# A change to a kernel

A Trainium2 kernel in raw Bass. Each change is traced through the code before it is run; then its result is given, and at the end why.

## The inputs

From the reference program:

~~~python
kernel_name = 'mk_xattn_ffn_d2_seqx_r4_1f1418'
~~~

The reference program's inputs, by name, type and shape:

~~~text
x: float32 [8, 256, 512]
ctx_2048: float32 [8, 256, 512]
mask_BxS2_ff1: float32 [8, 256]
L0_xattn_Wq: float32 [512, 512]
L0_xattn_bq: float32 [512]
L0_xattn_Wk: float32 [512, 512]
L0_xattn_bk: float32 [512]
L0_xattn_Wv: float32 [512, 512]
L0_xattn_bv: float32 [512]
L0_xattn_Wqf: float32 [64, 32]
L0_xattn_Wkf: float32 [64, 32]
L0_xattn_Wo: float32 [512, 512]
L0_xattn_bo: float32 [512]
L0_ffn_w_gate: float32 [1664, 512]
L0_ffn_w_up: float32 [1664, 512]
L0_ffn_w_down: float32 [512, 1664]
L1_xattn_wq: float32 [512, 2048]
L1_xattn_wk: float32 [512, 512]
L1_xattn_wv: float32 [512, 512]
L1_xattn_wo: float32 [2048, 512]
L1_xattn_wk_ctx: float32 [512, 512]
L1_xattn_wv_ctx: float32 [512, 512]
L1_xattn_q_norm_w: float32 [128]
L1_xattn_k_norm_w: float32 [128]
L1_ffn_gate_w: float32 [2048, 512]
L1_ffn_gate_b: float32 [2048]
L1_ffn_val_w: float32 [2048, 512]
L1_ffn_val_b: float32 [2048]
L1_ffn_out_w: float32 [512, 2048]
L1_ffn_out_b: float32 [512]
~~~

## The kernel

This version passes the check below. Parts that the changes do not touch are left out, as marked.

~~~python
# ... lines 1 to 4 stand in the diff
F32R = mybir.dt.float32r
BF16 = mybir.dt.bfloat16
ALU = mybir.AluOpType
ACT = mybir.ActivationFunctionType
AX = mybir.AxisListType
P = 128
B, S, D = 8, 256, 512
TB = S // P
NT = B * TB
KC = D // P
H0, HD0, FD = 16, 32, 64
PAIRS = H0 // 2
HW = HD0 + 1
# ... lines 18 to 23 stand in the diff
def f32(ap):
    return ap.bitcast(F32)
def flat(t3):
    return t3[:, :, :].rearrange("p a b -> p (a b)")
# ... lines 28 to 35 left out
class Tensors:
    def __init__(self, nc, ctx, phase):
        self.nc, self.ctx, self.phase, self.semaphores = nc, ctx, phase, []
    def sb(self, name, shape, dt=F32):
        return self.ctx.enter_context(self.nc.sbuf_tensor(f"{self.phase}_{name}", shape, dt))
    def pair(self, name, shape):
        return self.sb(name + "_hi", shape, F32R), self.sb(name + "_lo", shape, F32R)
    def ps(self, name, shape, dt=F32):
        return self.ctx.enter_context(self.nc.psum_tensor(f"{self.phase}_{name}", shape, dt))
    def sem(self, name):
        self.semaphores.append(self.nc.alloc_semaphore(f"{self.phase}_{name}"))
        return self.semaphores[-1]
    def sems(self, prefix, names):
        return {n: self.sem(f"{prefix}_{n}") for n in names.split()}
def end_phase(nc, t):
    nc.clear_and_free_semaphores(t.semaphores)
# ... lines 52 to 58 stand in the diff
    NST = 4
    stage = t.sb("stage", [P, NST, 2 * D])
# ... lines 61 to 67 left out
    x_ln = t.sb("x_ln", [P, TB, D])
    x_res = t.sb("x_res", [P, TB, D])
# ... lines 70 to 74 left out
    xn = t.sb("xn", [P, TB, D])
# ... lines 76 to 83 left out
    rden = t.sb("rden", [P, TB, H0])
# ... lines 85 to 90 stand in the diff
    loaded = t.sems("loaded", "const feat x ctx res mask " + " ".join(f"stage{i}" for i in range(NST)))
    init_done, half_ready, feat_zero = t.sem("init_done"), t.sem("half_ready"), t.sem("feat_zero")
    split_hi, split_lo = t.sem("split_hi"), t.sem("split_lo")
    ln_stats, ln_mom, ln_var, ln_rstd, xn_ready = (t.sem(n) for n in ("ln_stats", "ln_mom", "ln_var", "ln_rstd", "xn_ready"))
    den_done, rden_done, res_ready, stored = (t.sem(n) for n in ("den_done", "rden_done", "res_ready", "stored"))
    weights = [(d["WkT"], wk), (d["WqT"], wq), (d["WvT"], wv), (d["WoT"], wo)]
    NCH = 2 * len(weights)
    ready = {"k": 2, "q": 4, "v": 6, "o": 8}
    x_b = d["x"].rearrange("(b t p) n -> b p t n", p=P, t=TB)
    xw_b = d["xw"].rearrange("(b t p) n -> b p t n", p=P, t=TB)
# ... lines 101 to 108 stand in the diff
        return k < B, k > 0, k + 1 < B
    with nc.Block() as block:
        @block.sync
        def _(sp):
            sp.dma_start(x_ln[:, :, :], x_b[0]).then_inc(loaded["x"], 16)
            sp.dma_start(ctx_raw[:, :, :], d["ctxT"][0]).then_inc(loaded["ctx"], 16)
            for c in range(NCH):
# ... lines 116 to 127 left out
                src = weights[c // 2][0][:, (c % 2) * 2 * D:(c % 2 + 1) * 2 * D]
# ... lines 129 to 134 stand in the diff
                    sp.wait_ge(done["ctx"], b + 1)
                    sp.dma_start(ctx_raw[:, :, :], d["ctxT"][b + 1]).then_inc(loaded["ctx"], 16)
                    sp.wait_ge(done["kf"], 2 * (b + 1))
                    sp.dma_start(mask_b[:, :], d["mask"][b + 1]).then_inc(loaded["mask"], 16)
                if back:
                    sp.wait_ge(done["y"], b)
                    sp.dma_start(xw_b[b - 1], y[:, :, :]).then_inc(stored, 16)
# ... lines 142 to 147 stand in the diff
            def transposes(ps, rows):
# ... lines 149 to 186 left out
            def turn(b, k):
                front, back, _ = parts(k)
                if front:
# ... lines 190 to 195 stand in the diff
                        pe.wait_ge(done["qfb"], b)
# ... lines 197 to 243 left out
        def _(act):
# ... lines 245 to 256 left out
            def turn(b, k):
                front, back, prep = parts(k)
                if back:
# ... lines 260 to 262 left out
                    for h in range(2):
                        src = per_bank(area[2])[64 * h:64 * h + 64].rearrange("p k (r c) -> p k r c", r=4)
# ... lines 265 to 268 left out
                if front:
# ... lines 270 to 278 left out
                        act.wait_ge(full["kf1"], b)
# ... lines 280 to 285 stand in the diff
                    act.wait_ge(full["qT"], b + 1)
# ... lines 287 to 291 left out
                if back:
                    act.wait_ge(full["oT"], b)
# ... lines 294 to 299 stand in the diff
                    act.wait_ge(full["qfa"], b + 1)
# ... lines 301 to 305 left out
            run(act, turn)
# ... lines 307 to 312 stand in the diff
            def rstd_of(b):
                pool.wait_ge(ln_mom, b + 1)
                pool.tensor_tensor(var[:, :], moments[:, :, 1], eps[:, :], ALU.add).then_inc(ln_var, 1)
# ... lines 316 to 329 left out
            def turn(b, k):
                front, _, prep = parts(k)
                if prep:
                    rstd_of(b + 1)
                    ctx_lo(b + 1)
                if front:
                    res_bias(b)
            run(pool, turn)
        @block.vector
        def _(dve):
# ... lines 340 to 368 left out
            def lo_part(step, dst, ps, n):
                dve.wait_ge(hi[step], n)
# ... lines 371 to 376 stand in the diff
                        for c in range(ready["k"], NCH):
                            weight_lo(c)
                if back:
                    for tt in range(TB):
                        heads = per_bank(area[2 + tt]).rearrange("p k (h c) -> p k h c", c=HW)
                        dve.wait_ge(full[f"o{tt}"], b)
                        if tt == 0 and k > 1:
                            dve.wait_ge(full["oT"], b - 1)
                        dve.tensor_scalar(den[:, tt, :].rearrange("p (k h) -> p k h", k=2), heads[:, :, :, HD0], 1e-8, None, ALU.add).then_inc(den_done, 1)
                        dve.wait_ge(den_done, 2 * b + tt - 1)
                        dve.reciprocal(rden[:, tt, :], den[:, tt, :]).then_inc(rden_done, 1)
                        dve.wait_ge(rden_done, 2 * b + tt - 1)
                        dve.tensor_tensor(o_rows[:, tt, :].rearrange("p (k h e) -> p k h e", k=2, e=HD0), heads[:, :, :, 0:HD0],
                                          rden[:, tt, :].rearrange("p (k h) -> p k h", k=2).unsqueeze(3).broadcast_to([P, 2, 8, HD0]),
# ... lines 391 to 396 stand in the diff
                    dve.wait_ge(loaded["mask"], 16 * (b + 1))
                    if back:
                        dve.wait_ge(full["kv"], b)
                    for tt, a in ((0, 3), (1, 1)):
                        dve.wait_ge(full[f"kf{tt}"], b + 1)
# ... lines 402 to 407 stand in the diff
                    if k > 1:
# ... lines 409 to 414 stand in the diff
                        ins = dve.tensor_tensor(v[:, tt, :, 0:HD0], area[0][:, tt * D:tt * D + D].rearrange("p (h e) -> p h e", e=HD0),
                                                bv[:, :].rearrange("p (h e) -> p h e", e=HD0), ALU.add)
# ... lines 417 to 440 stand in the diff
    half, eps, magic = (consts[:, i:i + 1] for i in range(3))
    carrier = t.sb("carrier", [P, 1])
    if biased:
        gate_b, up_b, down_b = t.sb("gate_b", [P, width]), t.sb("up_b", [P, width]), t.sb("down_b", [P, D])
    x_ln, x_res, xn, xq_f = (t.sb(n, [P, D]) for n in ("x_ln", "x_res", "xn", "xq_f"))
    xq = t.sb("xq", [P, D], BF16)
    xqT = t.sb("xqT", [P, KC, P], BF16)
# ... lines 448 to 450 left out
    gate, h = t.sb("gate", [P, width]), t.sb("h", [P, width])
    up = t.sb("up", [P, width]) if biased else None
    h_max, h_top, h_step, h_inv, h_dq = t.sb("h_max", [P, 2]), *(t.sb(n, [P, 1]) for n in ("h_top", "h_step", "h_inv", "h_dq"))
    hq = t.sb("hq", [P, width], BF16)
    hqT = t.sb("hqT", [P, HC, P], BF16)
    y = t.sb("y", [P, D])
    if not biased:
        y_stats, y_moments, y_var, y_rstd = t.sb("y_stats", [P, 6]), t.sb("y_moments", [P, 2]), t.sb("y_var", [P, 1]), t.sb("y_rstd", [P, 1])
# ... lines 459 to 477 stand in the diff
        with eng.Fori(3, NT - 2) as n:
            tile(n, 3)
        for n in range(NT - 2, NT + (1 if biased else 2)):
            tile(n, n)
    def parts(k):
        return k < NT, 1 <= k <= NT, not biased and k >= 2, k + 1 < NT, k + 2 < NT
# ... lines 484 to 500 stand in the diff
                    sp.wait_ge(ln["xn"], n + 2)
                    sp.dma_start(x_ln[:, :], x_t[n + 2]).then_inc(loaded["x"], 16)
                if late:
                    sp.wait_ge(done["ynT"], n - 1)
                    sp.dma_start(d["xnT"][n - 2], ynT[:, :, :]).then_inc(storedT, 16)
                if mid:
                    sp.wait_ge(done["y"], n)
                    sp.dma_start(out_t[n - 1], y[:, :]).then_inc(stored, 16)
                if front:
                    sp.dma_start(x_res[:, :], x_t[n]).then_inc(loaded["res"], 16)
            run(sp, tile)
            sp.wait_ge(stored, 16 * NT)
            if not biased:
# ... lines 514 to 526 stand in the diff
                for c in range(KC):
                    mm = pe.transpose(area[2][:, :].bitcast(BF16)[:, c * P:c * P + P], xq[:, c * P:c * P + P], ident_b[:, :])
                mm.then_inc(full["xqT"], 1)
            x_T(0)
            def tile(n, k):
# ... lines 532 to 539 stand in the diff
                        for w, a, name in ((w_gate, 0, "gate"), (w_up, 1, "up")):
                            if a == 1 and half_no == 0 and k > 0:
                                pe.wait_ge(done["up"], 2 * n)
                                if k > 1:
# ... lines 544 to 549 stand in the diff
                                    mm = pe.matmul(area[2 * half_no + a][:, q * 512:q * 512 + Q4], xqT[:, c, :],
# ... lines 551 to 564 left out
                if late:
                    pe.wait_ge(lny["yn"], n - 1)
                    if front:
                        pe.wait_ge(done["up"], 2 * n + 2)
                    else:
                        pe.wait_ge(done["ynT"], n - 2)
                    for c in range(KC):
                        mm = pe.transpose(area[3][:, c * P:c * P + P], yn[:, c * P:c * P + P], ident[:, :])
# ... lines 573 to 579 stand in the diff
                    else:
# ... lines 581 to 587 left out
        def halves(ps):
            return ps[:, :].rearrange("p (k c) -> p k c", k=2)[:, :, 0:Q4]
        def hid(tensor, half_no):
# ... lines 591 to 604 stand in the diff
                act.wait_ge(ln["inv"], n + 1)
                if k > 0:
                    act.wait_ge(ln["xq"], n)
                act.activation(xq_f[:, :], xn[:, :], ACT.Identity, bias=magic, scale=x_inv[:, :]).then_inc(ln["xq_f"], 1)
            def evict_xT(n):
                act.wait_ge(full["xqT"], n + 1)
# ... lines 611 to 614 left out
            def tile(n, k):
                front, mid, late, next_x, prep = parts(k)
# ... lines 617 to 642 left out
                if front:
                    act.wait_ge(hs["inv"], n + 1)
                    for half_no in range(2):
                        act.activation(hid(h, half_no), hid(h, half_no), ACT.Identity, bias=magic, scale=h_inv[:, :]).then_inc(hs["hq_f"], 1)
# ... lines 647 to 649 left out
        @block.gpsimd
# ... lines 651 to 658 stand in the diff
                pool.wait_ge(chain["var"], n)
                pool.tensor_tensor(r[:, :], v[:, :], half, ALU.pow).then_inc(chain["rstd"], 1)
            def round_x(n, k):
                pool.wait_ge(ln["xq_f"], n + 1)
                if k > 0:
                    pool.wait_ge(full["xqT"], n)
# ... lines 665 to 670 left out
            def tile(n, k):
                front, mid, late, _, prep = parts(k)
# ... lines 673 to 681 left out
                if front:
                    for half_no in range(2):
# ... lines 684 to 686 left out
                        pool.tensor_tensor(hid(hq, half_no), hid(h, half_no), magic.unsqueeze(2).broadcast_to([P, 2, Q4]),
                                           ALU.subtract).then_inc(hs["hq"], 1)
                if prep:
                    round_x(n + 2, 2)
                if mid and not biased:
                    rstd_of(lny, y_moments, y_var, y_rstd, n)
# ... lines 693 to 715 stand in the diff
                dve.memset(carrier[:, :], 0.0)
                dve.bn_aggr(mom[:, :], st[:, :]).then_inc(chain["mom"], 1)
            def normalise(chain, dst, src, mom, r, n):
                dve.wait_ge(chain["rstd"], n)
                dve.tensor_scalar(dst[:, :], src[:, :], mom[:, 0:1], r[:, :], ALU.subtract, ALU.mult)\
                   .then_inc(chain["xn" if chain is ln else "yn"], 1)
# ... lines 722 to 724 left out
            def x_scale(n, k):
# ... lines 726 to 729 left out
                dve.tensor_reduce(x_max[:, :], xn[:, :], AX.X, ALU.max, apply_absolute_value=True).then_inc(ln["max"], 1)
                dve.wait_ge(ln["max"], n + 1)
                if k > 0:
                    dve.wait_ge(ln["dq"], n)
                dve.tensor_scalar(x_step[:, :], x_max[:, :], Q_EPS, 1.0 / 127.0, ALU.max, ALU.mult).then_inc(ln["step"], 1)
                dve.wait_ge(ln["step"], n + 1)
# ... lines 736 to 742 stand in the diff
            x_moments(1)
            x_scale(1, 1)
            def gate_up_biased(n, half_no, k):
                if half_no == 0:
                    dve.wait_ge(ln["dq"], n + 1)
                    if k > 0:
                        dve.wait_ge(hs["prod"], 2 * n)
                dve.wait_ge(full["gate"], 2 * n + half_no + 1)
                dve.scalar_tensor_tensor(out=hid(gate, half_no), in0=halves(area[2 * half_no]), scalar=x_dq[:, 0:1],
                                         in1=hid(gate_b, half_no), op0=ALU.mult, op1=ALU.add).then_inc(done["gate"], 1)
                dve.wait_ge(full["up"], 2 * n + half_no + 1)
                dve.scalar_tensor_tensor(out=hid(up, half_no), in0=halves(area[2 * half_no + 1]), scalar=x_dq[:, 1:2],
                                         in1=hid(up_b, half_no), op0=ALU.mult, op1=ALU.add).then_inc(done["up"], 1)
# ... lines 756 to 766 left out
            def tile(n, k):
                front, mid, late, next_x, prep = parts(k)
# ... lines 769 to 811 left out
                if front:
                    dve.tensor_tensor(h_dq[:, :], h_step[:, :], w_scale[:, 2:3], ALU.mult).then_inc(hs["dq"], 1)
                if prep:
# ... lines 815 to 821 stand in the diff
    def keys_of(tt):
# ... lines 823 to 829 stand in the diff
    cos, sin = t.sb("cos", [P, TB, HD1]), t.sb("sin", [P, TB, HD1])
    q_cos, q_sin, k_cos, k_sin = (t.sb(n, [P, TB, HD1]) for n in ("q_cos", "q_sin", "k_cos", "k_sin"))
    consts = t.sb("consts", [P, 2 + 2 * HG])
# ... lines 833 to 845 left out
    v = t.pair("v", [P, KB, HD1])
    s_max, n_bias, p_sum, p_inv = (t.sb(n, [P, 4, 2]) for n in ("s_max", "n_bias", "p_sum", "p_inv"))
    probs = t.sb("probs", [P, 4, 2, KB * P])
# ... lines 849 to 855 stand in the diff
    lo_half, hi_half = slice(0, 512), slice(512, 1024)
    qT_ps = [pD[:, lo_half], pD[:, hi_half]]
# ... lines 858 to 861 left out
    wo_ps = [pA[:, hi_half], pC[:, hi_half]]
    full = t.sems("full", "q qT0 qT1 kv kv_ctx keysT s pT o wo")
    hi = t.sems("hi", "qT keysT v pT oT xn ctx w")
    done = t.sems("done", "q qT kv kv_ctx keysT s pT o wo xn ctx")
    w_lo = t.sem("w_lo")
    loaded = t.sems("loaded", "const xn ctx res wq wkv wo")
    init_done, tables, rope_w = t.sem("init_done"), t.sem("tables"), t.sem("rope_w")
    lk = t.sems("lk", "sqq ssq sseq scq qa qb sqk ssk ssek rk ka krot max bias psum pinv p ysum")
    stored = t.sem("stored")
    src_b = src.rearrange("(b t p) n -> b p t n", p=P, t=TB)
    dst_b = dst.rearrange("(b t p) n -> b p t n", p=P, t=TB)
# ... lines 873 to 888 left out
    with nc.Block() as block:
        @block.sync
        def _(sp):
# ... lines 892 to 898 left out
            for name, dst_c in (("qw", q_w), ("kw", k_w)):
                w = row_bcast(d[name], HD1)
                sp.dma_start(dst_c[:, 0, :], w).then_inc(loaded["const"], 16)
                sp.dma_start(dst_c[:, 1, 0:64], w[:, 64:128]).then_inc(loaded["const"], 16)
                sp.dma_start(dst_c[:, 1, 64:128], w[:, 0:64]).then_inc(loaded["const"], 16)
# ... lines 904 to 936 stand in the diff
            def query(tt, n, w_group):
                if tt == 0:
                    pe.wait_ge(done["xn"], n + 1)
                    pe.wait_ge(w_lo, w_group)
# ... lines 941 to 983 left out
            def turn(g, b, n, pos):
                first, last = pos == "first", pos == "last"
# ... lines 986 to 1025 left out
                values(1, n)
# ... lines 1027 to 1032 stand in the diff
        def _(act):
            act.wait_ge(loaded["const"], 16 * 10)
# ... lines 1035 to 1071 left out
            def exps(u, n, first):
# ... lines 1073 to 1076 left out
                for j in range(2):
                    h = 2 * (u % 2) + j
                    ins = act.activation(probs[:, u, j, 0:kb * P], s_area[u][:, j * 512:j * 512 + kb * P], ACT.Exp,
                                         bias=n_bias[:, u, j:j + 1], scale=q_scale[:, u // 2, h:h + 1],
                                         accum_out=p_sum[:, u, j:j + 1])
# ... lines 1082 to 1091 left out
            def turn(g, b, n, pos):
                first, last = pos == "first", pos == "last"
                for tt in range(TB):
                    act.wait_ge(full[f"qT{tt}"], n + 1)
                    act.copy(qT[0][:, :, tt * P:tt * P + P], qT_ps[tt].rearrange("p (h q) -> p h q", h=HG)).then_inc(hi["qT"], 1)
                kv_part("kv", 0, n, first)
                if not last:
                    xn_hi(n + 2)
                if pos == "end":
                    weights_hi("wq", g + 2)
                kv_part("kv_ctx", 1, n, first)
                if pos == "end":
                    weights_hi("wkv", g + 2)
                act.wait_ge(full["keysT"], n + 1)
                act.copy(flat(keysT[0]), keysT_ps).then_inc(hi["keysT"], 1)
                if pos == "start":
                    weights_hi("wo", g + 1)
# ... lines 1109 to 1114 stand in the diff
                    probsT_hi(u, n)
# ... lines 1116 to 1126 stand in the diff
            for i, (out, table, w) in enumerate(((q_cos, cos, q_w[:, 0, :]), (q_sin, sin, q_w[:, 1, :]),
# ... lines 1128 to 1157 left out
            def turn(g, b, n, pos):
                last = pos == "last"
                if pos != "first":
                    pool.wait_ge(done["s"], 4 * n)
                q_pow(2 * n + 1, 0)
                q_pow(2 * n + 2, 1)
                k_norm(0, n)
                if not last:
                    xn_lo(n + 2)
                k_norm(1, n)
                if not last:
                    q_row(2 * n + 3, 0)
                    ctx_lo(n + 2)
                    q_row(2 * n + 4, 1)
            turns(pool, turn)
        @block.vector
        def _(dve):
            def weight_lo(which, k):
                dve.wait_ge(hi["w"], k)
                pair_t, raw = {"wq": (wq, flat(raw_wq)), "wkv": (wkv, raw_wkv[:, 0, :, :].rearrange("p a b -> p (a b)")),
# ... lines 1178 to 1248 left out
            def oT_lo(tt, n):
                lo_of([oT[z][:, :, tt * P:tt * P + P] for z in range(2)], o_ps[tt].rearrange("p (h q) -> p h q", h=HG),
                      hi["oT"], 2 * n + tt + 1, done["o"])
            def residual(tt, n, first):
# ... lines 1253 to 1263 stand in the diff
                kv_part(0, "kv", n, first)
# ... lines 1265 to 1270 stand in the diff
                if not first:
                    residual(1, n - 1, False)
# ... lines 1273 to 1278 stand in the diff
                row_max(1, n)
                row_max(2, n)
                normalise(0, n)
                row_max(3, n)
                normalise(1, n)
                normalise(2, n)
                probsT_lo(0, n)
                normalise(3, n)
                probsT_lo(1, n)
                probsT_lo(2, n)
                probsT_lo(3, n)
                oT_lo(0, n)
# ... lines 1291 to 1314 stand in the diff
    f = np.float32
    L = {}
# ... lines 1317 to 1321 left out
    for n in "qk":
        L[f"b{n}"] = a[f"L0_xattn_b{n}"].reshape(KC, P).T
# ... lines 1324 to 1335 stand in the diff
    for name, k, v in (("wkv", "wk", "wv"), ("wkv_ctx", "wk_ctx", "wv_ctx")):
        L[name] = np.stack([tiled(np.concatenate([x, y], 1), KC)
                            for x, y in zip(groups(a[f"L1_xattn_{k}"], HD1), groups(a[f"L1_xattn_{v}"], HD1))])
    L["wo"] = np.stack([tiled(w, HG) for w in a["L1_xattn_wo"].reshape(G1, HG * HD1, D)])
# ... lines 1340 to 1349 left out
    for name, arr in L.items():
        arr = np.ascontiguousarray(arr)
# ... lines 1352 to 1357 stand in the diff
    r = run(nc, [arrays], core_ids=[0])
    return r.results[0]["out_0"].reshape(B, S, D)
~~~

## The check

Each version is built for the chip and then run in the instruction-level simulator with its race detector on. The run must end, and the outputs must be finite and agree with the reference within bounds. A version can fail by a data race, a semaphore race, a deadlock, NaN or inf, wrong values, a read of memory that it has not written, or a refusal by the build. The simulator fills memory that was never written with NaN and refuses most reads of bytes that still belong to an earlier tile.

## Change 1, to the kernel above

~~~diff
--- before.py
+++ after.py
@@ -1,4 +1,5 @@
 from contextlib import ExitStack
+import numpy as np
 import concourse.bass as bass
 from concourse import mybir
 F32 = mybir.dt.float32
@@ -18,6 +19,7 @@
 H1, G1, HD1 = 16, 4, 128
 HG = H1 // G1
 I0, I1 = 1664, 2048
+TWC0, TWC1 = B // 2, B
 LN_EPS, RMS_EPS, Q_EPS = 1e-5, 1e-6, 1e-5
 MAGIC = 1.5 * 2.0 ** 23
 NEG = -1.0e30
@@ -52,7 +54,62 @@
     nc.all_engine_barrier()
 def row_bcast(vec, n):
     return vec.rearrange("(a n) -> a n", a=1).broadcast_to([P, n])
-def linear_attention_phase(nc, d, stack):
+class TernaryWeights:
+    def __init__(self, t, raw_dram, out_dram, w_scale):
+        self.raw_dram, self.out_dram, self.w_scale = raw_dram, out_dram, w_scale
+        self.chunks, self.width = raw_dram.shape[0], raw_dram.shape[3]
+        self.raw = t.sb("tw_raw", [P, 3, self.width])
+        self.out = t.sb("tw_out", [P, 3, self.width], BF16)
+        self.below = t.sb("tw_below", [P, self.width], BF16)
+        self.part, self.total = t.sb("tw_part", [P, 3]), t.sb("tw_total", [P, 3])
+        self.thr = t.sb("tw_thr", [P, 2, 3])
+        self.ones = t.sb("tw_ones", [P, P])
+        self.loaded, self.abs_done, self.summed, self.full, self.scaled, self.below_done, self.ternary, self.stored, self.ones_set = (
+            t.sem("tw_" + n) for n in "loaded abs_done summed full scaled below_done ternary stored ones_set".split())
+    def load(self, sp, c):
+        sp.dma_start(self.raw[:, :, :], self.raw_dram[c]).then_inc(self.loaded, 16)
+    def store(self, sp, c):
+        sp.dma_start(self.out_dram[c], self.out[:, :, :]).then_inc(self.stored, 16)
+    def abs_sum(self, act, c, j, first):
+        if j == 0:
+            act.wait_ge(self.loaded, 16 * (c + 1))
+            if not first:
+                act.wait_ge(self.summed, c)
+        if j or not first:
+            act.wait_ge(self.abs_done, 3 * c + j)
+        act.activation(self.below[:, :], self.raw[:, j, :], ACT.Abs, accum_out=self.part[:, j:j + 1]).then_inc(self.abs_done, 1)
+    def add_up(self, dve, c, first):
+        dve.wait_ge(self.abs_done, 3 * (c + 1))
+        if first:
+            dve.tensor_copy(self.total[:, :], self.part[:, :]).then_inc(self.summed, 1)
+        else:
+            dve.wait_ge(self.summed, c)
+            dve.tensor_tensor(self.total[:, :], self.total[:, :], self.part[:, :], ALU.add).then_inc(self.summed, 1)
+    def sum_partitions(self, pe, ps):
+        pe.wait_ge(self.ones_set, 1)
+        pe.wait_ge(self.summed, self.chunks)
+        pe.matmul(ps[:, 0:3], self.ones[:, :], self.total[:, :], start=True, stop=True).then_inc(self.full, 1)
+        pe.wait_ge(self.scaled, 1)
+    def thresholds(self, dve, ps):
+        dve.wait_ge(self.full, 1)
+        dve.tensor_scalar(self.w_scale[:, :], ps[:, 0:3], 1.0 / (P * self.chunks * self.width), Q_EPS, ALU.mult, ALU.max).then_inc(self.scaled, 1)
+        dve.wait_ge(self.scaled, 1)
+        for i, sign in enumerate((0.5, -0.5)):
+            dve.tensor_scalar(self.thr[:, i, :], self.w_scale[:, :], sign, None, ALU.mult).then_inc(self.scaled, 1)
+    def ternarise(self, dve, c, j, first):
+        if j == 0:
+            dve.wait_ge(self.loaded, 16 * (self.chunks + c + 1))
+            if first:
+                dve.wait_ge(self.scaled, 3)
+            else:
+                dve.wait_ge(self.stored, 16 * c)
+        if j or not first:
+            dve.wait_ge(self.ternary, 3 * c + j)
+        dve.tensor_scalar(self.below[:, :], self.raw[:, j, :], self.thr[:, 1, j:j + 1], None, ALU.is_lt).then_inc(self.below_done, 1)
+        dve.wait_ge(self.below_done, 3 * c + j + 1)
+        dve.scalar_tensor_tensor(out=self.out[:, j, :], in0=self.raw[:, j, :], scalar=self.thr[:, 0, j:j + 1], in1=self.below[:, :],
+                                 op0=ALU.is_gt, op1=ALU.subtract).then_inc(self.ternary, 1)
+def linear_attention_phase(nc, d, stack, w_scale):
     t = Tensors(nc, stack, "a")
     wq, wk, wv, wo = (t.pair(n, [P, KC, D]) for n in ("wq", "wk", "wv", "wo"))
     feat = t.sb("feat", [P, 2, 4 * FD])
@@ -85,6 +142,8 @@
     o_rows = t.sb("o_rows", [P, TB, D])
     y = t.sb("y", [P, TB, D])
     area = [t.ps(f"ps{i}", [P, 1024]) for i in range(4)]
+    tw = TernaryWeights(t, d["b_w"], d["b_ternary"], w_scale)
+    TWC = tw.chunks
     full = t.sems("full", "xnT kT o0 o1 qT oT kf0 kf1 y v qfa qfb kv")
     hi = t.sems("hi", "xnT oT ctx")
     done = t.sems("done", "xnT kT o qT oT kf y v qfa qfb kv ctx")
@@ -101,8 +160,11 @@
     def run(eng, turn):
         turn(0, 0)
         turn(1, 1)
-        with eng.Fori(2, B - 1) as b:
+        with eng.Fori(2, TWC) as b:
             turn(b, 2)
+        turn(TWC, TWC)
+        with eng.Fori(TWC + 1, B - 1) as b:
+            turn(b, TWC + 1)
         turn(B - 1, B - 1)
         turn(B, B)
     def parts(k):
@@ -129,6 +191,17 @@
                 sp.dma_start(stage[:, c % NST, :], src).then_inc(loaded[f"stage{c % NST}"], 16)
             def turn(b, k):
                 front, back, prep = parts(k)
+                if k < TWC:
+                    if k > 0:
+                        sp.wait_ge(tw.abs_done, 3 * b)
+                    tw.load(sp, b)
+                elif front:
+                    if k == TWC:
+                        sp.wait_ge(tw.abs_done, 3 * TWC)
+                    else:
+                        sp.wait_ge(tw.ternary, 3 * (b - TWC))
+                        tw.store(sp, b - TWC - 1)
+                    tw.load(sp, b - TWC)
                 if prep:
                     sp.wait_ge(xn_ready, b + 1)
                     sp.dma_start(x_ln[:, :, :], x_b[b + 1]).then_inc(loaded["x"], 16)
@@ -142,6 +215,9 @@
                 if front:
                     sp.dma_start(x_res[:, :, :], x_b[b]).then_inc(loaded["res"], 16)
             run(sp, turn)
+            sp.wait_ge(tw.ternary, 3 * TWC)
+            tw.store(sp, TWC - 1)
+            sp.wait_ge(tw.stored, 16 * TWC)
             sp.wait_ge(stored, 16 * B)
         @block.tensor
         def _(pe):
@@ -190,6 +266,8 @@
                     pe.wait_ge(xn_ready, b + 1)
                     if back:
                         pe.wait_ge(done["v"], b)
+                    if k == TWC:
+                        tw.sum_partitions(pe, area[0])
                     transposes(area[0], xn).then_inc(full["xnT"], 1)
                     pe.wait_ge(done["ctx"], b + 1)
                     if back:
@@ -280,6 +358,8 @@
                     for c in range(KC):
                         ins = act.activation(kT[:, c, :], area[1][:, c * S:c * S + S], ACT.Identity, bias=bqk[:, 1, c:c + 1])
                     ins.then_inc(done["kT"], 1)
+                    if k < TWC:
+                        tw.abs_sum(act, b, 0, k == 0)
                     if not back:
                         for c in range(ready["q"], NCH):
                             weight_hi(c)
@@ -294,6 +374,9 @@
                     if k > 1:
                         act.wait_ge(full["y"], b - 1)
                     act.copy(flat(oT[0]), area[2][:, :]).then_inc(hi["oT"], 1)
+                if k < TWC:
+                    tw.abs_sum(act, b, 1, k == 0)
+                    tw.abs_sum(act, b, 2, k == 0)
                 if prep:
                     ctx_hi(b + 1, False)
                 if front:
@@ -307,6 +390,7 @@
         @block.gpsimd
         def _(pool):
             pool.memset(feat[:, :, :], 0.0).then_inc(feat_zero, 1)
+            pool.memset(tw.ones[:, :], 1.0).then_inc(tw.ones_set, 1)
             pool.memset(half[:, :], -0.5)
             pool.memset(eps[:, :], LN_EPS).then_inc(half_ready, 1)
             pool.memset(kv[:, :, :], 0.0).then_inc(init_done, 1)
@@ -371,6 +455,8 @@
                 dve.tensor_tensor(dst[1], ps, f32(dst[0]), ALU.subtract).then_inc(done[step], 1)
             def turn(b, k):
                 front, back, prep = parts(k)
+                if k == TWC:
+                    tw.thresholds(dve, area[0])
                 if front:
                     lo_part("xnT", [xnT[z][:, :, :] for z in range(2)], area[0][:, :].rearrange("p (c s) -> p c s", c=KC), b + 1)
                     if not back:
@@ -391,6 +477,8 @@
                                           ALU.mult).then_inc(done["o"], 1)
                 if prep:
                     layernorm(b + 1)
+                if TWC <= k < B:
+                    tw.ternarise(dve, b - TWC, 0, k == TWC)
                 if back:
                     lo_part("oT", [oT[z][:, :, :] for z in range(2)], area[2][:, :].rearrange("p (c s) -> p c s", c=KC), b)
                 if front:
@@ -402,6 +490,8 @@
                         dve.tensor_scalar(kf[:, tt, :], area[a][:, :], 0.0, mask_b[:, tt:tt + 1], ALU.max, ALU.mult).then_inc(done["kf"], 1)
                 if prep:
                     normalise(b + 1, False)
+                if TWC <= k < B:
+                    tw.ternarise(dve, b - TWC, 1, k == TWC)
                 if back:
                     dve.wait_ge(full["y"], b)
                     dve.wait_ge(res_ready, b)
@@ -409,6 +499,10 @@
                         dve.wait_ge(stored, 16 * (b - 1))
                     dve.tensor_tensor(y[:, :, :], area[2][:, :].rearrange("p (t n) -> p t n", t=TB), x_res[:, :, :],
                                       ALU.add).then_inc(done["y"], 1)
+                if TWC <= k < B:
+                    tw.ternarise(dve, b - TWC, 2, k == TWC)
+                if k < TWC:
+                    tw.add_up(dve, b, k == 0)
                 if front:
                     dve.wait_ge(full["v"], b + 1)
                     for tt in range(TB):
@@ -417,24 +511,13 @@
                     ins.then_inc(done["v"], 1)
             run(dve, turn)
     end_phase(nc, t)
-def ffn_phase(nc, d, stack, phase, width, biased, src, dst):
+def ffn_phase(nc, d, stack, phase, width, biased, src, dst, w_scale):
     t = Tensors(nc, stack, phase)
     HC = width // P
     Q4 = width // 4
     H2 = width // 2
-    WSZ = KC * width
-    NCH, CH = 4, WSZ // 4
-    raw = [t.sb(f"raw{i}", [P, WSZ]) for i in range(2)]
-    junk = t.sb("junk", [P, CH])
-    below = t.sb("below", [P, CH], BF16)
     w_gate, w_up = t.sb("w_gate", [P, KC, width], BF16), t.sb("w_up", [P, KC, width], BF16)
     w_down = t.sb("w_down", [P, HC, D], BF16)
-    flat_w = [flat(w_gate), flat(w_up), flat(w_down)]
-    abs_sum = t.sb("abs_sum", [P, 3, NCH])
-    w_total = t.sb("w_total", [P, 3])
-    w_scale = t.sb("w_scale", [P, 3])
-    w_thr = t.sb("w_thr", [P, 2, 3])
-    ones = t.sb("ones", [P, P])
     ident = t.sb("ident", [P, P])
     ident_b = t.sb("ident_b", [P, P], BF16)
     consts = t.sb("consts", [P, 3])
@@ -459,19 +542,16 @@
         yn = t.sb("yn", [P, D])
         ynT = t.sb("ynT", [P, KC, P])
     area = [t.ps(f"ps{i}", [P, 1024]) for i in range(4)]
-    full = t.sems("full", "xqT ynT gate up hqT_lo hqT y stat")
+    full = t.sems("full", "xqT ynT gate up hqT_lo hqT y")
     done = t.sems("done", "xqT ynT gate up hqT_lo hqT_hi y")
-    loaded = t.sems("loaded", "const x res raw0 raw1")
-    abs_done, stat_read, scale_done, below_done, ternary = (t.sem(n) for n in ("abs_done", "stat_read", "scale_done", "below_done", "ternary"))
+    loaded = t.sems("loaded", "const bias x res gate up down")
     init_done, ident_ready = t.sem("init_done"), t.sem("ident_ready")
     ln = t.sems("ln", "stats mom var rstd xn max step inv dq xq_f xq")
     lny = t.sems("lny", "stats mom var rstd yn") if not biased else None
     hs = t.sems("h", "prod max top step inv dq hq_f hq silu y_part")
     stored, storedT = t.sem("stored"), t.sem("storedT")
-    raws = [d[f"{phase}_gate"], d[f"{phase}_up"], d[f"{phase}_down"]]
     x_t = src.rearrange("(t p) n -> t p n", p=P)
     out_t = dst.rearrange("(t p) n -> t p n", p=P)
-    NCONST = 4 if biased else 1
     def run(eng, tile):
         for n in range(3):
             tile(n, n)
@@ -484,17 +564,17 @@
     with nc.Block() as block:
         @block.sync
         def _(sp):
-            for j in range(2):
-                sp.dma_start(raw[j][:, :], raws[j]).then_inc(loaded[f"raw{j}"], 16)
+            sp.dma_start(x_ln[:, :], x_t[0]).then_inc(loaded["x"], 16)
             sp.dma_start(ident[:, :], d["ident"]).then_inc(loaded["const"], 16)
+            for j, (name, w) in enumerate((("gate", w_gate), ("up", w_up), ("down", w_down))):
+                sp.dma_start(flat(w).rearrange("p (c n) -> p c n", c=d[f"{phase}_ternary"].shape[0]),
+                             d[f"{phase}_ternary"][:, :, j, :].rearrange("c p n -> p c n")).then_inc(loaded[name], 16)
+                if j == 1:
+                    sp.wait_ge(ln["xn"], 1)
+                    sp.dma_start(x_ln[:, :], x_t[1]).then_inc(loaded["x"], 16)
             if biased:
                 for dst, src, n in ((gate_b, "gate_b", width), (up_b, "up_b", width), (down_b, "down_b", D)):
-                    sp.dma_start(dst[:, :], row_bcast(d[src], n)).then_inc(loaded["const"], 16)
-            sp.dma_start(x_ln[:, :], x_t[0]).then_inc(loaded["x"], 16)
-            sp.wait_ge(ternary, NCH)
-            sp.dma_start(raw[0][:, :], raws[2]).then_inc(loaded["raw0"], 16)
-            sp.wait_ge(ln["xn"], 1)
-            sp.dma_start(x_ln[:, :], x_t[1]).then_inc(loaded["x"], 16)
+                    sp.dma_start(dst[:, :], row_bcast(d[src], n)).then_inc(loaded["bias"], 16)
             def tile(n, k):
                 front, mid, late, _, prep = parts(k)
                 if prep:
@@ -514,13 +594,6 @@
                 sp.wait_ge(storedT, 16 * NT)
         @block.tensor
         def _(pe):
-            pe.wait_ge(init_done, 1)
-            for j in range(3):
-                pe.wait_ge(abs_done, NCH * (j + 1))
-                if j:
-                    pe.wait_ge(stat_read, j)
-                pe.matmul(area[0][:, 0:NCH], ones[:, :], abs_sum[:, j, :], start=True, stop=True).then_inc(full["stat"], 1)
-            pe.wait_ge(stat_read, 3)
             pe.wait_ge(ident_ready, 1)
             def x_T(n):
                 pe.wait_ge(ln["xq"], n + 1)
@@ -532,8 +605,6 @@
                 front, mid, late, next_x, _ = parts(k)
                 if front:
                     pe.wait_ge(done["xqT"], n + 1)
-                    if k == 0:
-                        pe.wait_ge(ternary, 2 * NCH)
                     if k > 1:
                         pe.wait_ge(done["hqT_hi"], n - 1)
                     for half_no in range(2):
@@ -544,6 +615,8 @@
                                     pe.wait_ge(done["y"], n - 1)
                             if a == 1 and half_no == 1 and late and k > 2:
                                 pe.wait_ge(done["ynT"], n - 2)
+                            if half_no == 0 and k == 0:
+                                pe.wait_ge(loaded[name], 16)
                             for q in range(2):
                                 col = half_no * H2 + q * Q4
                                 for c in range(KC):
@@ -573,7 +646,7 @@
                     mm.then_inc(full["ynT"], 1)
                 if mid:
                     if k == 1:
-                        pe.wait_ge(ternary, 3 * NCH)
+                        pe.wait_ge(loaded["down"], 16)
                     pe.wait_ge(done["hqT_lo"], n)
                     if front:
                         pe.wait_ge(done["up"], 2 * n + 1)
@@ -591,14 +664,7 @@
             return tensor[:, half_no * H2:half_no * H2 + H2].rearrange("p (k c) -> p k c", k=2)
         @block.scalar
         def _(act):
-            for j in range(3):
-                act.wait_ge(loaded[f"raw{j % 2}"], 16 * (j // 2 + 1))
-                for i in range(NCH):
-                    if i or j:
-                        act.wait_ge(abs_done, NCH * j + i)
-                    act.activation(junk[:, :], raw[j % 2][:, i * CH:i * CH + CH], ACT.Abs,
-                                   accum_out=abs_sum[:, j, i:i + 1]).then_inc(abs_done, 1)
-            act.wait_ge(loaded["const"], 16 * NCONST)
+            act.wait_ge(loaded["const"], 16)
             act.copy(ident_b[:, :], ident[:, :]).then_inc(ident_ready, 1)
             act.wait_ge(init_done, 1)
             def quantise_x(n, k):
@@ -651,8 +717,7 @@
         def _(pool):
             pool.memset(half, -0.5)
             pool.memset(eps, LN_EPS)
-            pool.memset(magic, MAGIC)
-            pool.memset(ones[:, :], 1.0).then_inc(init_done, 1)
+            pool.memset(magic, MAGIC).then_inc(init_done, 1)
             def rstd_of(chain, mom, v, r, n):
                 pool.wait_ge(chain["mom"], n)
                 pool.tensor_tensor(v[:, :], mom[:, 1:2], eps, ALU.add).then_inc(chain["var"], 1)
@@ -693,23 +758,6 @@
             run(pool, tile)
         @block.vector
         def _(dve):
-            for j in range(3):
-                dve.wait_ge(full["stat"], j + 1)
-                dve.tensor_reduce(w_total[:, j:j + 1], area[0][:, 0:NCH], AX.X, ALU.add).then_inc(stat_read, 1)
-                dve.wait_ge(stat_read, j + 1)
-                dve.tensor_scalar(w_scale[:, j:j + 1], w_total[:, j:j + 1], 1.0 / (P * WSZ), Q_EPS, ALU.mult, ALU.max).then_inc(scale_done, 1)
-                dve.wait_ge(scale_done, 3 * j + 1)
-                for i, sign in enumerate((0.5, -0.5)):
-                    dve.tensor_scalar(w_thr[:, i, j:j + 1], w_scale[:, j:j + 1], sign, None, ALU.mult).then_inc(scale_done, 1)
-                dve.wait_ge(scale_done, 3 * j + 3)
-                for i in range(NCH):
-                    src = raw[j % 2][:, i * CH:i * CH + CH]
-                    if i or j:
-                        dve.wait_ge(ternary, NCH * j + i)
-                    dve.tensor_scalar(below[:, :], src, w_thr[:, 1, j:j + 1], None, ALU.is_lt).then_inc(below_done, 1)
-                    dve.wait_ge(below_done, NCH * j + i + 1)
-                    dve.scalar_tensor_tensor(out=flat_w[j][:, i * CH:i * CH + CH], in0=src, scalar=w_thr[:, 0, j:j + 1], in1=below[:, :],
-                                             op0=ALU.is_gt, op1=ALU.subtract).then_inc(ternary, 1)
             def moments_of(chain, st, mom, src, n):
                 dve.bn_stats(st[:, :], src[:, :]).then_inc(chain["stats"], 1)
                 dve.wait_ge(chain["stats"], n)
@@ -736,7 +784,8 @@
                 dve.reciprocal(x_inv[:, :], x_step[:, :]).then_inc(ln["inv"], 1)
             def dequant_x(n):
                 dve.tensor_tensor(x_dq[:, :], x_step[:, :].broadcast_to([P, 2]), w_scale[:, 0:2], ALU.mult).then_inc(ln["dq"], 1)
-            dve.wait_ge(scale_done, 9)
+            if biased:
+                dve.wait_ge(loaded["bias"], 16 * 3)
             x_moments(0)
             x_scale(0, 0)
             dequant_x(0)
@@ -815,7 +864,7 @@
                     x_scale(n + 2, 2)
             run(dve, tile)
     end_phase(nc, t)
-def softmax_attention_phase(nc, d, stack, src, dst):
+def softmax_attention_phase(nc, d, stack, src, dst, w_scale):
     t = Tensors(nc, stack, "c")
     KB = 2 * TB
     LAST = G1 * B - 1
@@ -823,7 +872,8 @@
         return TB + tt + 1
     wq, wkv, wkv_ctx = t.pair("wq", [P, KC, HG * HD1]), t.pair("wkv", [P, KC, 2 * HD1]), t.pair("wkv_ctx", [P, KC, 2 * HD1])
     wo = t.pair("wo", [P, HG, D])
-    raw_wq, raw_wkv, raw_wo = t.sb("raw_wq", [P, KC, HG * HD1]), t.sb("raw_wkv", [P, 2, KC, 2 * HD1]), t.sb("raw_wo", [P, HG, D])
+    raw_wq, raw_wkv = t.sb("raw_wq", [P, KC, HG * HD1]), t.sb("raw_wkv", [P, 2, KC, 2 * HD1])
+    raw_wo = raw_wq
     raw_xn, raw_ctx = t.sb("raw_xn", [P, KC, TB, P]), t.sb("raw_ctx", [P, KC, S])
     xnT, ctxT = t.pair("xnT", [P, KC, S]), t.pair("ctxT", [P, KC, S])
     q_w, k_w = t.sb("q_w", [P, 2, HD1]), t.sb("k_w", [P, 2, HD1])
@@ -849,7 +899,7 @@
     probsT = [t.pair(f"probsT{tt}", [P, keys_of(tt), HG, P]) for tt in range(TB)]
     oT = t.pair("oT", [P, HG, S])
     x_res = t.sb("x_res", [P, TB, D])
-    y = t.sb("y", [P, TB, D])
+    tw = TernaryWeights(t, d["d_w"], d["d_ternary"], w_scale)
     pA, pB, pC, pD = (t.ps(n, [P, 1024]) for n in "ABCD")
     s_area = [pA, pB, pC, pD]
     t_area = [pB, pC, pD, pB]
@@ -904,33 +954,47 @@
             sp.dma_start(raw_ctx[:, :, :], d["ctxT"][0]).then_inc(loaded["ctx"], 16)
             for i, name in enumerate(("wkv", "wkv_ctx")):
                 sp.dma_start(raw_wkv[:, i, :, :], d[name][0].rearrange("p (k n) -> p k n", k=KC)).then_inc(loaded["wkv"], 16)
+            sp.wait_ge(w_lo, 1)
             sp.dma_start(raw_wo[:, :, :], d["wo"][0].rearrange("p (k n) -> p k n", k=HG)).then_inc(loaded["wo"], 16)
             def turn(g, b, n, pos):
+                first_group, last_group = isinstance(g, int) and g == 0, isinstance(g, int) and g == G1 - 1
+                if first_group:
+                    if pos != "first":
+                        sp.wait_ge(tw.abs_done, 3 * n)
+                    tw.load(sp, b)
+                elif last_group:
+                    if pos == "start":
+                        sp.wait_ge(tw.abs_done, 3 * B)
+                    else:
+                        sp.wait_ge(tw.ternary, 3 * b)
+                        tw.store(sp, b - 1)
+                    tw.load(sp, b)
                 nxt = 0 if pos in ("end",) else b + 1
                 if pos != "last":
                     sp.wait_ge(done["xn"], n + 1)
                     load_xn(nxt)
                     sp.wait_ge(done["ctx"], n + 1)
                     sp.dma_start(raw_ctx[:, :, :], d["ctxT"][nxt]).then_inc(loaded["ctx"], 16)
-                if pos in ("first", "start"):
-                    ng = G1 - 1 if isinstance(g, int) and g == G1 - 1 else g + 1
-                    if not (isinstance(g, int) and g == G1 - 1):
-                        sp.wait_ge(w_lo, 4 * g + 3)
-                        sp.dma_start(raw_wq[:, :, :], d["wq"][ng].rearrange("p (k n) -> p k n", k=KC)).then_inc(loaded["wq"], 16)
-                        for i, name in enumerate(("wkv", "wkv_ctx")):
-                            sp.dma_start(raw_wkv[:, i, :, :], d[name][ng].rearrange("p (k n) -> p k n", k=KC)).then_inc(loaded["wkv"], 16)
                 if pos != "first":
                     sp.wait_ge(done["wo"], 2 * n)
-                    sp.dma_start(dst_b[(b - 1) if pos not in ("start",) else B - 1], y[:, :, :]).then_inc(stored, 16)
+                    sp.dma_start(dst_b[(b - 1) if pos not in ("start",) else B - 1], x_res[:, :, :]).then_inc(stored, 16)
                     sp.wait_ge(stored, 16 * n)
                 res = src_b if isinstance(g, int) and g == 0 else dst_b
                 sp.dma_start(x_res[:, :, :], res[b]).then_inc(loaded["res"], 16)
-                if pos in ("first", "start") and not (isinstance(g, int) and g == G1 - 1):
+                if pos in ("first", "start") and not last_group:
                     sp.wait_ge(w_lo, 4 * g + 4)
+                    sp.dma_start(raw_wq[:, :, :], d["wq"][g + 1].rearrange("p (k n) -> p k n", k=KC)).then_inc(loaded["wq"], 16)
+                    for i, name in enumerate(("wkv", "wkv_ctx")):
+                        sp.dma_start(raw_wkv[:, i, :, :], d[name][g + 1].rearrange("p (k n) -> p k n", k=KC)).then_inc(loaded["wkv"], 16)
+                if pos == "end":
+                    sp.wait_ge(w_lo, 4 * g + 5)
                     sp.dma_start(raw_wo[:, :, :], d["wo"][g + 1].rearrange("p (k n) -> p k n", k=HG)).then_inc(loaded["wo"], 16)
             turns(sp, turn)
             sp.wait_ge(done["wo"], 2 * (LAST + 1))
-            sp.dma_start(dst_b[B - 1], y[:, :, :]).then_inc(stored, 16)
+            sp.dma_start(dst_b[B - 1], x_res[:, :, :]).then_inc(stored, 16)
+            sp.wait_ge(tw.ternary, 3 * B)
+            tw.store(sp, B - 1)
+            sp.wait_ge(tw.stored, 16 * B)
             sp.wait_ge(stored, 16 * (LAST + 1))
         @block.tensor
         def _(pe):
@@ -1027,6 +1091,8 @@
                 if pos in ("first", "start"):
                     pe.wait_ge(w_lo, 4 * g + 4)
                 project(0, n)
+                if pos == "end" and isinstance(g, int):
+                    tw.sum_partitions(pe, pD)
             turns(pe, turn)
             project(1, LAST)
         @block.scalar
@@ -1109,6 +1175,8 @@
                 if not last:
                     square_q(2 * n + 3, 0)
                     ctx_hi(n + 2)
+                if isinstance(g, int) and g == 0:
+                    tw.abs_sum(act, b, 0, first)
                 for u in range(4):
                     exps(u, n, first)
                 for u in range(4):
@@ -1116,11 +1184,16 @@
                 oT_hi(0, n)
                 if not last:
                     square_q(2 * n + 4, 1)
+                if isinstance(g, int) and g == 0:
+                    tw.abs_sum(act, b, 1, first)
                 oT_hi(1, n)
+                if isinstance(g, int) and g == 0:
+                    tw.abs_sum(act, b, 2, first)
             turns(act, turn)
         @block.gpsimd
         def _(pool):
             pool.memset(half, -0.5)
+            pool.memset(tw.ones[:, :], 1.0).then_inc(tw.ones_set, 1)
             pool.memset(q_eps, RMS_EPS)
             pool.memset(k_eps, HD1 * RMS_EPS).then_inc(init_done, 1)
             pool.wait_ge(loaded["const"], 16 * 10)
@@ -1253,11 +1326,10 @@
                 dve.wait_ge(full["wo"], 2 * n + tt + 1)
                 if tt == 0:
                     dve.wait_ge(loaded["res"], 16 * (n + 1))
-                    if not first:
-                        dve.wait_ge(stored, 16 * n)
-                dve.tensor_tensor(y[:, tt, :], wo_ps[tt], x_res[:, tt, :], ALU.add).then_inc(done["wo"], 1)
+                dve.tensor_tensor(x_res[:, tt, :], wo_ps[tt], x_res[:, tt, :], ALU.add).then_inc(done["wo"], 1)
             def turn(g, b, n, pos):
                 first, last = pos == "first", pos == "last"
+                first_group, last_group = isinstance(g, int) and g == 0, isinstance(g, int) and g == G1 - 1
                 for tt in range(TB):
                     lo_of([qT[z][:, :, tt * P:tt * P + P] for z in range(2)], qT_ps[tt].rearrange("p (h q) -> p h q", h=HG),
                           hi["qT"], 2 * n + tt + 1, done["qT"])
@@ -1265,6 +1337,8 @@
                 if pos == "end":
                     weight_lo("wq", 4 * g + 5)
                 kv_part(1, "kv_ctx", n, first)
+                if last_group:
+                    tw.ternarise(dve, b, 0, pos == "start")
                 if pos == "end":
                     weight_lo("wkv", 4 * g + 6)
                     weight_lo("wkv_ctx", 4 * g + 7)
@@ -1273,6 +1347,8 @@
                 lo_of([flat(keysT[z]) for z in range(2)], keysT_ps, hi["keysT"], n + 1, done["keysT"])
                 if pos == "start":
                     weight_lo("wo", 4 * g + 4)
+                if last_group:
+                    tw.ternarise(dve, b, 1, pos == "start")
                 if not last:
                     q_row(2 * n + 3, 0)
                 row_max(0, n)
@@ -1291,24 +1367,33 @@
                 if not last:
                     q_row(2 * n + 4, 1)
                 oT_lo(1, n)
+                if last_group:
+                    tw.ternarise(dve, b, 2, pos == "start")
                 residual(0, n, first)
+                if first_group:
+                    tw.add_up(dve, b, first)
+                    if pos == "end":
+                        tw.thresholds(dve, pD)
             turns(dve, turn)
             residual(1, LAST, False)
     end_phase(nc, t)
 def build(nc, d):
-    with ExitStack() as stack:
-        linear_attention_phase(nc, d, stack)
-    with ExitStack() as stack:
-        ffn_phase(nc, d, stack, "b", I0, False, d["xw"], d["xw"])
-    with ExitStack() as stack:
-        softmax_attention_phase(nc, d, stack, d["xw"], d["xw"])
-    with ExitStack() as stack:
-        ffn_phase(nc, d, stack, "d", I1, True, d["xw"], d["out"])
+    with ExitStack() as whole:
+        w_scale = [whole.enter_context(nc.sbuf_tensor(f"w_scale{i}", [P, 3], F32)) for i in range(2)]
+        with ExitStack() as stack:
+            linear_attention_phase(nc, d, stack, w_scale[0])
+        with ExitStack() as stack:
+            ffn_phase(nc, d, stack, "b", I0, False, d["xw"], d["xw"], w_scale[0])
+        with ExitStack() as stack:
+            softmax_attention_phase(nc, d, stack, d["xw"], d["xw"], w_scale[1])
+        with ExitStack() as stack:
+            ffn_phase(nc, d, stack, "d", I1, True, d["xw"], d["out"], w_scale[1])
 def tiled(a, chunks):
     n = a.shape[1]
     return a.reshape(chunks, P, n).transpose(1, 0, 2).reshape(P, chunks * n)
+def chunked(mats, chunks):
+    return np.stack([m.reshape(P, chunks, -1).transpose(1, 0, 2) for m in mats], axis=2)
 def kernel(**inputs):
-    import numpy as np
     import concourse.bacc as bacc
     from concourse.bass_utils import run_bass_kernel_spmd as run
     a = {k: np.asarray(v) for k, v in inputs.items()}
@@ -1324,12 +1409,8 @@
         L[f"W{n}fT"] = a[f"L0_xattn_W{n}f"].T
     for n in "vo":
         L[f"b{n}"] = a[f"L0_xattn_b{n}"]
-    L["b_gate"] = tiled(a["L0_ffn_w_gate"].T, KC)
-    L["b_up"] = tiled(a["L0_ffn_w_up"].T, KC)
-    L["b_down"] = tiled(a["L0_ffn_w_down"].T, I0 // P)
-    L["d_gate"] = tiled(a["L1_ffn_gate_w"].T, KC)
-    L["d_up"] = tiled(a["L1_ffn_val_w"].T, KC)
-    L["d_down"] = tiled(a["L1_ffn_out_w"].T, I1 // P)
+    L["b_w"] = chunked([tiled(a["L0_ffn_w_gate"].T, KC), tiled(a["L0_ffn_w_up"].T, KC), tiled(a["L0_ffn_w_down"].T, I0 // P)], TWC0)
+    L["d_w"] = chunked([tiled(a["L1_ffn_gate_w"].T, KC), tiled(a["L1_ffn_val_w"].T, KC), tiled(a["L1_ffn_out_w"].T, I1 // P)], TWC1)
     L["gate_b"], L["up_b"], L["down_b"] = a["L1_ffn_gate_b"], a["L1_ffn_val_b"], a["L1_ffn_out_b"]
     groups = lambda w, n: [w[:, g * n:(g + 1) * n] for g in range(G1)]
     L["wq"] = np.stack([tiled(w, KC) for w in groups(a["L1_xattn_wq"], HG * HD1)])
@@ -1352,6 +1433,8 @@
         arrays[f"in_{name}"] = arr
         d[name] = nc.dram_tensor(f"in_{name}", arr.shape, mybir.dt.from_np(arr.dtype), kind="ExternalInput").ap()
     d["out"] = nc.dram_tensor("out_0", (B * S, D), F32, kind="ExternalOutput").ap()
+    for phase in "bd":
+        d[f"{phase}_ternary"] = nc.dram_tensor(f"{phase}_ternary", L[f"{phase}_w"].shape, BF16, kind="Internal").ap()
     d["xw"] = nc.dram_tensor("xw", (B * S, D), F32, kind="Internal").ap()
     d["xnT"] = nc.dram_tensor("xnT", (NT, P, KC, P), F32, kind="Internal").ap()
     build(nc, d)
~~~

### Trace

1. Diff, in order.
 - Imports: `numpy` moves to module level. New constants `TWC0, TWC1 = B // 2, B`, that is 4 and 8.
 - `TernaryWeights`: SBUF `raw`, `out`, `below`, `part`, `total`, `thr`, `ones`, and nine semaphores.
 - Phase a: `run` is split at 4. SP loads and stores chunks, ACT sums, PE uses `area[0][:, 0:3]`, DVE ternarises, Pool sets `ones`.
 - `ffn_phase`: raw weights, statistics and their waits are removed. Ternary weights come by DMA on `gate`, `up`, `down`, and biases on a new semaphore `bias`. The SP prologue is reordered, and the DVE prologue gets a new wait.
 - Phase c: `raw_wo = raw_wq`, the residual is added in place in `x_res`, and `tw` work runs in the first and last groups on `pD`.
 - `build`: two `w_scale` tensors outlive the phases. Host side: `chunked` arrays and `*_ternary` DRAM tensors.

2. Shapes. For phase b, `tiled` gives [128, 4·1664 = 6656]. `chunked(..., 4)` gives [4, 128, 3, 1664], so `raw_dram[c]` is [128, 3, 1664], matching `raw`. For d, 8192/8 = 1024. The down matrices have 13·512 = 6656 and 16·512 = 8192 columns, the same sizes. The divisor `P * chunks * width` is 128·6656 or 128·8192, the old `P * WSZ`. The ffn load views `flat(w)` as `(c n)`, the inverse of the chunking.

3. Phase a trips. `run` gives 0, 1, Fori 2..3, 4, Fori 5..6, 7, 8. SP at b = 0 loads chunk 0. At b = 3 it waits `abs_done` 9 and loads chunk 3. At b = 4 it waits 12 and reloads chunk 0. At b = 5 it waits `ternary` 3, stores 0 and loads 1. At b = 7 it waits 9, stores 2 and loads 3. At b = 8 `front` is false. The tail waits 12, stores 3 and waits 64. Each load follows the last reader of `raw`, and only one DMA is in flight per semaphore, which keeps the full-count rule of the Trainium skill's DMA page.

4. Can turn 0 of phase a hang, since `abs_sum(act, b, 0, ...)` needs a load that SP issues only after all eight staged weight chunks? With `NST = 4`, chunk 7 needs chunk 3 split. ACT resumes at `range(ready["q"], NCH)`, from 4, after `abs_sum`, so chunks 0 to 3 have their high part already. DVE does the low parts from 2 right after `xnT`. The printed lines show no cycle; lines 116 to 127 are left out.

5. PE at b = 4 waits `done["v"]` 4, then `summed` 4, which DVE gives in turn 3. It writes `area[0]` columns 0:3, then waits `scaled` 1. DVE opens turn 4 with `thresholds`, waiting `full` 1. The later transpose into `area[0]` follows `scaled` 1, so the PSUM read is ordered. `below` passes from ACT to DVE after `abs_done` 12, through `add_up`. `thr` is read after `scaled` 3. `out` is rewritten only after `stored` 16·c.

6. Phase b, prologue order. SP issues `x_ln` 0, `ident`, gate, up, then waits `ln["xn"]` 1, loads `x_ln` 1, then down. DVE's prologue has no new wait here because `biased` is false: `x_moments(0)` starts on `loaded["x"]`, then `normalise` raises `ln["xn"]`. SP passes. PE waits `loaded[name]` 16 for gate and up, and `loaded["down"]` at k = 1.

7. What did the deleted block also order? Formerly Pool's `init_done` led through PE, `full["stat"]` and DVE to `chain["mom"]`, ahead of Pool's read of `eps`. Now the first `mom` does not depend on Pool. Is `memset(eps)` to `tensor_tensor(..., eps, ...)` unordered? Each value stays on its own partition, and the GPSIMD page of the Trainium skill warns about reads across cores. Whether Pool waits on `init_done` lies in lines 665 to 670, left out. This stays a possible data race, not a shown one.

8. Phase c, shared raw buffer. The `wo` 0 load waits `w_lo` 1, after `wq` 0 is split. The `wq` g+1 load waits `w_lo` 4g+4, after `wo` g is split. The `wo` g+1 load waits 4g+5 in the `end` turn, and DVE's `weight_lo("wq", 4g+5)` is in that same turn, fed by ACT after `kv_part("kv", ...)`. The turns agree, so the alias is ordered.

9. In-place residual. SP at turn n waits `done["wo"]` 2n, stores `x_res`, waits `stored` 16n and loads the next. `residual(0, n)` waits `loaded["res"]` 16(n+1). The removed DVE wait on `stored` is covered by that load.

10. Phase c, `pD`. `sum_partitions(pe, pD)` runs after `summed` 8, which follows DVE's `probsT_lo` and `oT_lo`. Is a next-turn `qT` already in `qT_ps[0] = pD[:, lo_half]`? PE's lines 986 to 1025 are left out, so this is not decided. SBUF growth here is 20,992 added by the large `tw` buffers less 12,288 removed; the total cannot be formed.

11. Phase d, with `biased` true, prologue traced afresh. SP runs:
 `for j, (name, w) in enumerate(...)`: j = 0 gate, j = 1 up, and then
 `if j == 1: sp.wait_ge(ln["xn"], 1)`, before `x_ln` 1 and before j = 2.
 Only after the whole loop comes
 `sp.dma_start(dst[:, :], row_bcast(d[src], n)).then_inc(loaded["bias"], 16)`, three times.
 DVE runs
 `if biased: dve.wait_ge(loaded["bias"], 16 * 3)`
 and only then `x_moments(0)` and `x_scale(0, 0)`.

12. Who else could raise `ln["xn"]`? The increment is `.then_inc(chain["xn" if chain is ln else "yn"], 1)` inside `normalise`, which DVE issues. It waits `chain["rstd"]`, from Pool, which waits `chain["mom"]`, from DVE's `bn_aggr`. All of it stands behind the bias wait in DVE's stream. At that moment `loaded["bias"]` is 0 and `ln["xn"]` is 0. SP needs 1 on `ln["xn"]` to reach the bias DMAs; DVE needs 48 on `bias` to reach `normalise`. Neither can move.

13. Could an earlier increment satisfy either? Phase b's semaphores carry their own names and are cleared by `end_phase`. The DVE wait stands where `dve.wait_ge(scale_done, 9)` stood, in the block body and not inside a function. In the old code the bias DMAs preceded the `ln["xn"]` wait; the reordering made the cycle. PE, ACT and Pool then starve too.

14. Weighing. The cycle between SP and DVE at the start of phase d holds on every schedule. The `eps` ordering of step 7 and the `pD` reuse of step 10 come earlier but rest on lines left out. Phases a to c otherwise close. The forecast is a hang on entering the biased ffn phase.

Verdict before the run: it deadlocks (chance of passing: 3 in 100).

### Result

The version deadlocked.

~~~text
DeadlockException: Deadlock detected!
simulate(): machine quiescent with 20 timeline(s) still parked — deadlock:
  core 0 I-8295: parked on SemWait { wait: SyncWait { sync_type: semaphore, id: 127, ant_name: Some("d_ln_xn"), wait_mode: sem_ge_imm, wait_value: Some(1), wait_reg: None }, receive_overhead_ns: 0 }
  core 0 I-8354: parked on SemWait { wait: SyncWait { sync_type: semaphore, id: 133, ant_name: Some("d_ln_xq"), wait_mode: sem_ge_imm, wait_value: Some(1), wait_reg: None }, receive_overhead_ns: 29 }
  core 0 I-8848: parked on SemWait { wait: SyncWait { sync_type: semaphore, id: 130, ant_name: Some("d_ln_inv"), wait_mode: sem_ge_imm, wait_value: Some(1), wait_reg: None }, receive_overhead_ns: 8 }
  core 0 I-8980: parked on SemWait { wait: SyncWait { sync_type: semaphore, id: 124, ant_name: Some("d_ln_mom"), wait_mode: sem_ge_imm, wait_value: Some(1), wait_reg: None }, receive_overhead_ns: 35 }
[cut]
~~~

## Trying a fix

Steps 11 and 12 found this cycle. The parked wait on `d_ln_xn` for 1 is SP's; those on `d_ln_xq`, `d_ln_inv` and `d_ln_mom` are the starvation step 13 foresaw. The message is cut before any DVE wait on `bias` for 48 shows.

~~~diff
--- before.py
+++ after.py
@@ -785,9 +785,9 @@
             def dequant_x(n):
                 dve.tensor_tensor(x_dq[:, :], x_step[:, :].broadcast_to([P, 2]), w_scale[:, 0:2], ALU.mult).then_inc(ln["dq"], 1)
-            if biased:
-                dve.wait_ge(loaded["bias"], 16 * 3)
             x_moments(0)
             x_scale(0, 0)
             dequant_x(0)
+            if biased:
+                dve.wait_ge(loaded["bias"], 16 * 3)
             x_moments(1)
             x_scale(1, 1)
~~~

The first tile's normalisation needs no bias, so `ln["xn"]` reaches 1 before DVE waits for 48; SP then issues `x_ln` 1, down and the three bias loads. `gate_up_biased` still follows the wait, and no count or space changes. Phases a to c evidently ran to their end. A later fault in phase d could still be reported. Passing is likely. Chance of passing: 86 in 100.

The patched version passed the check.

The pass confirms that moving DVE's wait behind `dequant_x(0)` opens the cycle in the simulator; the patched version was not run on a chip. It cures the fault and keeps the late bias loads. It holds `x_moments(1)` and `x_scale(1, 1)`, which read no bias, behind those loads, as the failing version did. Issuing the bias loads before SP's `ln["xn"]` wait would also break the cycle, but was not tried.

## Why change 1 failed

The rule comes from the code: each wait's only supplier stands behind the other wait, one in SP's stream and one in DVE's. Before the change the bias loads stood ahead of SP's wait, and DVE's prologue did not open with a wait for them, so the order was safe. The cycle needs both the reordering that step 13 names and the new DVE wait. The Trainium skill's page on debugging hangs lists unsatisfiable semaphore waits as a cause of a kernel hang, so a chip would hang too (not run).

The trace in hindsight. The forecast was right. Step 11 decided it by setting SP's order beside DVE's, and step 12 closed the cycle by finding `normalise` as the supplier of `ln["xn"]`. The recounts hold: three bias loads of 16 make 48, and step 10's 20,992 and 12,288 bytes agree with the shapes. Steps 7 and 10 rested on left-out lines. The lines they doubt, `eps` ordering and the `pD` reuse, stand unchanged in the patched version, so the check found no fault in either; for the chip that settles nothing.

To carry over. When loads are moved behind a wait on one engine and a wait for those loads is put at the head of another engine's prologue, check whether the first wait's increment comes later in that second engine's stream, or depends on work that does. Trace the prologue once for each value of a flag such as `biased`.
